# A change to a kernel

A Trainium2 kernel in raw Bass. Each change is traced through the code before it is run; then its result is given, and at the end why.

## The reference

~~~python
import numpy as np
import jax
import jax.numpy as jnp
def _softmax(x, axis=-1):
    return jax.nn.softmax(x, axis=axis)
def _gelu(x):
    return jax.nn.gelu(x, approximate=True)
def _silu(x):
    return jax.nn.silu(x)
def _sigmoid(x):
    return jax.nn.sigmoid(x)
def _layernorm(x, axis=-1, eps=1e-05):
    m = jnp.mean(x, axis=axis, keepdims=True)
    v = jnp.var(x, axis=axis, keepdims=True)
    return (x - m) / jnp.sqrt(v + eps)
def _scatter_add(tgt, idx, src, axis=0):
    return tgt.at[idx].add(src)
def _segment_sum(src, seg, n):
    return jax.ops.segment_sum(src, seg, n)
kernel_name = 'mk_adj_preln_d2_adj_r2_67c38e'
def setup_inputs(seed: int=0):
    np.random.seed(seed)
    _w = jnp.asarray
    def _rec_inputs():
        import jax
        import jax.numpy as jnp
        _gk = jax.random.key(seed)
        x = -0.006082 + 1.001 * jax.random.normal(jax.random.fold_in(_gk, 1), (8192, 64), jnp.float32)
        _w = (1.0 + jnp.arange(8192, dtype=jnp.float32)) ** (-0.5)
        _w = _w / _w.mean()
        _pij = jnp.clip(0.000244141 * _w[:, None] * _w[None, :], 0.0, 1.0)
        _a = jax.random.uniform(jax.random.fold_in(_gk, 2), (8192, 8192)) < _pij
        adj = _a.astype(jnp.int32)
        return (x, adj)
    x, adj = _rec_inputs()
    def _L0_gnn_setup():
        import jax, jax.numpy as jnp
        import numpy as np
        ALPHA = 0.2
        NEG_INF = -9000000000000000.0
        key = jax.random.key(seed)
        k1, k2, k3, k4 = jax.random.split(key, 4)
        N, F_IN, F_OUT = (512, 64, 64)
        h = jax.random.normal(k1, (N, F_IN), dtype=jnp.float32)
        adj = jax.random.randint(k2, (N, N), 0, 2, dtype=jnp.int32)
        lim_W = 1.414 * np.sqrt(6.0 / (F_IN + F_OUT))
        W = jax.random.uniform(k3, (F_IN, F_OUT), minval=-lim_W, maxval=lim_W, dtype=jnp.float32)
        lim_a = 1.414 * np.sqrt(6.0 / (2 * F_OUT + 1))
        a = jax.random.uniform(k4, (2 * F_OUT, 1), minval=-lim_a, maxval=lim_a, dtype=jnp.float32)
        return {'h': h, 'adj': adj, 'W': W, 'a': a}
    _L0_gnn_all = _L0_gnn_setup()
    _L0_gnn_in = {k: v for k, v in _L0_gnn_all.items() if k in ('W', 'a')}
    del _L0_gnn_all
    def _L1_gnn_setup():
        import jax, jax.numpy as jnp
        import numpy as np
        ALPHA = 0.2
        MASK_VAL = -9000000000000000.0
        key = jax.random.key(seed)
        k1, k2, k3 = jax.random.split(key, 3)
        N, D = (4096, 64)
        h = jax.random.normal(k1, (N, D), dtype=jnp.float32)
        adj = jax.random.randint(k2, (N, N), 0, 2, dtype=jnp.int32)
        a = jax.random.normal(k3, (2 * D, 1), dtype=jnp.float32) * (1.414 / np.sqrt(D))
        return {'h': h, 'adj': adj, 'a': a}
    _L1_gnn_all = _L1_gnn_setup()
    _L1_gnn_in = {k: v for k, v in _L1_gnn_all.items() if k in ('a',)}
    del _L1_gnn_all
    return {'x': x, 'adj': adj, 'L0_gnn_W': _L0_gnn_in['W'], 'L0_gnn_a': _L0_gnn_in['a'], 'L1_gnn_a': _L1_gnn_in['a']}
def reference(x, adj, L0_gnn_W, L0_gnn_a, L1_gnn_a):
    import jax
    import jax.numpy as jnp
    def _L0_gnn_ref(h, adj, W, a):
        import jax, jax.numpy as jnp
        import numpy as np
        ALPHA = 0.2
        NEG_INF = -9000000000000000.0
        F_OUT = W.shape[1]
        Wh = h @ W
        a1, a2 = (a[:F_OUT, 0], a[F_OUT:, 0])
        e = (Wh @ a1)[:, None] + (Wh @ a2)[None, :]
        e = jax.nn.leaky_relu(e, negative_slope=ALPHA)
        scores = jnp.where(adj > 0, e, jnp.float32(NEG_INF))
        attention = jax.nn.softmax(scores, axis=1)
        h_prime = attention @ Wh
        return jax.nn.elu(h_prime)
    def _L1_gnn_ref(h, adj, a):
        import jax, jax.numpy as jnp
        import numpy as np
        ALPHA = 0.2
        MASK_VAL = -9000000000000000.0
        D = h.shape[1]
        wh1 = h @ a[:D, :]
        wh2 = h @ a[D:, :]
        e = wh1 + wh2.T
        e = jnp.where(e > 0, e, ALPHA * e)
        scores = jnp.where(adj > 0, e, MASK_VAL)
        attention = jax.nn.softmax(scores, axis=1)
        h_prime = attention @ h
        return jax.nn.relu(h_prime)
    h = jnp.maximum(_layernorm(x, axis=-1), 0.0)
    x = x + _L0_gnn_ref(h, adj, L0_gnn_W, L0_gnn_a)
    h = jnp.maximum(_layernorm(x, axis=-1), 0.0)
    x = x + _L1_gnn_ref(h, adj, L1_gnn_a)
    return x
_drawn_inputs = setup_inputs
def setup_inputs(seed=0):
    import zlib
    import numpy as np
    out = dict(_drawn_inputs(seed))
    spreads = {}
    factors = {}
    for name, (base, spread) in spreads.items():
        noise = np.random.default_rng([zlib.crc32(name.encode()), seed]).standard_normal(out[name].shape)
        drawn = base * np.exp(spread * noise) if base else spread * noise
        out[name] = jnp.asarray(drawn.astype(out[name].dtype))
    for name, factor in factors.items():
        out[name] = (out[name] * factor).astype(out[name].dtype)
    return out
~~~

## The kernel

This version passes the check below. Parts that the changes do not touch are left out, as marked.

~~~python
import concourse.bass as bass
from concourse import mybir
from contextlib import ExitStack
F32 = mybir.dt.float32
F16 = mybir.dt.float16
I32 = mybir.dt.int32
U32 = mybir.dt.uint32
I16 = mybir.dt.int16
ALU = mybir.AluOpType
ACT = mybir.ActivationFunctionType
AX = mybir.AxisListType
P = 128
ALPHA = 0.2
EPS = 1e-5
MASKED = -9.0e15
# ... lines 16 to 20 left out
SEG = 4
RING = 4
HEAD_UNITS = [
# ... lines 24 to 27 left out
HEAD = len(HEAD_UNITS)
# ... lines 29 to 38 left out
    out, at = [], 0
# ... lines 40 to 46 left out
def take_steps(t):
    rounds, units, levels = word_rounds_of(t), len(units_of(t)), levels_of(t)
# ... lines 49 to 52 left out
class Tile:
    def __init__(self, t, i=0):
        def so_far(of, tiles=None, per_turn=RING):
            return sum(of(k) for k in (range(t) if tiles is None else tiles)) + i * (per_turn * of(t))
        self.static, self.t = t, i * RING + t
        self.par, self.ring = t % 2, t % RING
        self.pair = i * (RING // 2) + t // 2
        self.units, self.chunks, self.groups = units_of(t), chunks_of(t), groups_of(t)
        self.segments, self.levels = segments_of(t), levels_of(t)
        self.slots = 8 * sum(r for r, _ in self.units)
        self.chunk = so_far(chunks_of)
        self.unit = so_far(lambda k: len(units_of(k)))
        self.segment = so_far(lambda k: len(segments_of(k)))
        self.group = so_far(groups_of)
        self.group_static = sum(groups_of(k) for k in range(t))
        self.ring_chunks = so_far(chunks_of, range(t % RING, t, RING), 1)
        self.take_step = so_far(take_steps)
        self.score_step = so_far(score_steps)
    def groups_until(self, back):
        return self.group - sum(groups_of(k) for k in range(self.static - back + 1, self.static))
class Window:
    def __init__(self, s, i, tiles):
        self.s, self.i, self.tiles = s, i, tiles
    def back(self, k):
        return Tile(self.s - k, self.i) if 0 <= self.s - k < self.tiles else None
def each_step(eng, tiles, lag, step, start=0):
    first = -(-(HEAD + lag) // RING) * RING
# ... lines 80 to 86 left out
def gat_kernel(nc, x_d, adj_d, w_d, a0_d, a1_d, out_d):
    N, D = x_d.shape
# ... lines 89 to 93 left out
    NU = sum(len(units_of(t)) for t in range(NT))
# ... lines 95 to 110 left out
    with ctx:
        def sb(name, shape, dt=F32):
            return ctx.enter_context(nc.sbuf_tensor(name, shape, dt))
        def sem(name):
            return ctx.enter_context(nc.semaphore(name))
        def by_tile(ap, width=D):
            return ap.rearrange("p (t d) -> p t d", d=width)
# ... lines 118 to 120 left out
        table3 = by_tile(table[:, :], R)
        x_all = sb("x_all", [P, SZ])
        x3 = by_tile(x_all[:, :])
        agg = sb("agg", [P, SZ])
        agg3 = by_tile(agg[:, :])
        big_scores = agg[:, SZ - C0 * P:SZ]
# ... lines 127 to 132 stand in the diff
        select = sb("select", [SEG, SEG * P])
        room = sb("room", [P, NU])
        eps = sb("eps", [P, 1])
        keys = sb("keys", [P, WORDS])
# ... lines 137 to 150 left out
        total = sb("total", [P, 1])
        place = sb("place", [P, KMAX + EMAX], F16)
        edge_f = sb("edge_f", [P, C0])
        missed = sb("missed", [P, NT])
        count_all = sb("count_all", [P, NU])
        first_all = sb("first_all", [P, NU])
        middle = sb("middle", [P, NU])
        half_count = sb("half_count", [P, NU])
        reach = sb("reach", [P, NU])
        index_all = sb("index_all", [P, NCH], U32)
        fault = sb("fault", [P, 4])
        flag = sb("flag", [1, 1], I32)
        index = [sb(f"index{r}", [P, C0 if r == 0 else CMAX], U32) for r in range(RING)]
        rows = [sb(f"rows{r}", [P, (C0 if r == 0 else CMAX) * RG]) for r in range(RING)]
        s2T = sb("s2T", [SEG, P])
        slope = sb("slope", [P, SEG * P])
        mask = sb("mask", [P, SEG * P])
        leaky = sb("leaky", [P, SEG * P])
# ... lines 169 to 171 left out
        den = sb("den", [P, RING])
        no_edge = sb("no_edge", [P, 2])
        rec = sb("rec", [P, 2])
        acc = sb("acc", [P, RING * D])
        acc3 = by_tile(acc[:, :])
# ... lines 177 to 180 left out
        pair_a, pair_b = sb("pair_a", [P, 2 * D]), sb("pair_b", [P, 2 * D])
        pair_s = sb("pair_s", [P, 4])
        root2 = sb("root2", [P, 2])
        stats = sb("stats", [P, 2 * 6])
        aggr = sb("aggr", [P, 4])
# ... lines 186 to 205 left out
        consts, dve_c = sem("consts_made"), sem("dve_const_step")
# ... lines 207 to 213 left out
        gates = sem("gate")
# ... lines 215 to 217 left out
        pool_1, pool_2, pool_3 = sem("pool_sum_step"), sem("pool_x_step"), sem("pool_h_step")
# ... lines 219 to 221 left out
        pool_m = sem("reach_made")
        class Table:
            def __init__(self, n):
                def s(name):
                    return sem(f"{name}_t{n}")
                self.n, self.layer = n, {0: 0, 2: 0, 3: 1}[n]
                self.step, self.act, self.var, self.root, self.h = (
                    s("dve_step"), s("act_step"), s("var_made"), s("root_made"), s("h_made"))
                self.wT_ps, self.wT, self.wa_ps, self.wa = s("wT_ps"), s("wT"), s("wa_ps"), s("wa")
                self.hT_ps, self.hT, self.rows_ps, self.rows = s("hT_ps"), s("hT"), s("rows_ps"), s("rows")
                self.mean_ps, self.mean, self.stored = s("mean_ps"), s("mean"), s("stored")
        class Attention:
            def __init__(self, n):
                def s(name):
                    self.signals.append(sem(f"{name}_{n}"))
                    return self.signals[-1]
                self.n, self.signals = n, []
                self.index_copied, self.rows_in = s("index_copied"), [s(f"rows_in{r}") for r in range(RING)]
                self.s2T_turned, self.s2T_made, self.s2_spread = s("s2T_turned"), s("s2T_made"), s("s2_spread")
                self.slope_made, self.distance_made, self.s2_read = (
                    s("slope_made"), s("distance_made"), s("s2_read"))
                self.masked, self.dve, self.shifted, self.probs = (
                    s("masked"), s("dve_score_step"), s("shifted"), s("probs_made"))
                self.turned, self.turned_copied, self.group_summed = (
                    s("turned"), s("turned_copied"), s("group_summed"))
                self.copied = s("sums_copied")
        class Dense:
            def __init__(self, n, spare=None):
                def s(name):
                    return spare.signals.pop() if spare else sem(f"dense_{name}_{n}")
                self.n = n
                self.s2, self.adj, self.dve, self.shifted, self.probs = (
                    s("s2"), s("adj_in"), s("dve_step"), s("shifted"), s("probs"))
                self.turned, self.copied, self.summed, self.done = s("turned"), s("copied"), s("summed"), s("done")
                self.post, self.neg, self.exp, self.x_in, self.x_out = s("post"), s("neg"), s("exp"), s("x_in"), s("x_out")
        first_table, dense_tables = Table(0), [Table(2), Table(3)]
        layers = [Attention(0), Attention(1)]
# ... lines 259 to 271 stand in the diff
        def gate(eng):
            eng.sem_inc(gates, 1)
        def col(ap, at, n=1):
            return ap[:, bass.ds(at, n)]
        def tiles_of(ap3, t, n=1):
            return ap3[:, bass.ds(t, n), :]
# ... lines 278 to 283 left out
        def rows_dma(eng, to_dram, ap_d, ap3, s):
            for part, view in ((slice(0, HEAD), head_of(ap_d)), (slice(HEAD, NT), tail_of(ap_d))):
                a, b = (view, ap3[:, part, :]) if to_dram else (ap3[:, part, :], view)
                eng.dma_start(a, b).then_inc(s, 16)
# ... lines 288 to 292 left out
        def _(sp):
            def load_tile(w):
                cur = w.back(0)
                if cur:
                    if cur.static >= 2:
                        sp.wait_ge(casts, cur.t * 2 - 2)
                    src = adj_head[w.s] if w.s < HEAD else adj_tail[w.i * RING + (w.s - HEAD)]
                    sp.dma_start(adj[cur.par][:, :], src).then_inc(adj_in[cur.par], 16)
                done = w.back(12)
                if done and w.s % 2 == 0:
                    sp.wait_ge(row_made, done.pair + 1)
# ... lines 304 to 339 left out
            with sp.If(dense < 1):
                def store(w):
                    done = w.back(3)
                    if done and w.s % RING == RING - 1:
                        sp.wait_ge(out_pairs, done.pair + 2)
# ... lines 345 to 347 left out
                        else:
                            dst = tail_of(out_d)[:, bass.ds(w.i * RING + (done.static - HEAD), RING), :]
                        sp.dma_start(dst, src).then_inc(out_in, 16)
                each_step(sp, NT, 3, store)
                sp.wait_ge(out_in, NT // RING * 16)
            with sp.If(dense > 0):
                rows_dma(sp, False, x_d, x3, x_again)
                for L, B in zip(dense_layers, dense_tables):
                    dense_loads(L, B)
                    sp.wait_ge(L.post, 1)
                    if L.n == 0:
                        rows_dma(sp, False, x_d, by_tile(x_b), L.x_in)
# ... lines 360 to 368 left out
        def _(pool):
            G = nc.gpsimd
            def make_consts():
                G.memset(identity[:, :], 0.0).then_inc(consts, 1)
                G.memset(before[:, :], 1.0).then_inc(consts, 1)
                pool.wait_ge(consts, 2)
                G.affine_select(out=identity[:, :], in_=identity[:, :], compare_op=ALU.not_equal, fill=1.0,
                                base=0, pattern=[[-1, P]], channel_multiplier=1).then_inc(consts, 1)
                G.affine_select(out=before[:, :], in_=before[:, :], compare_op=ALU.is_gt, fill=0.0,
                                base=0, pattern=[[1, P]], channel_multiplier=-1).then_inc(consts, 1)
                G.iota(word_no[:, :], [[1, WORDS]], base=-OFFSET, channel_multiplier=0,
                       allow_small_or_imprecise_dtypes=True).then_inc(consts, 1)
# ... lines 381 to 386 stand in the diff
                G.tensor_copy(index[cur.ring][:, 0:cur.chunks], col(index_all, cur.chunk, cur.chunks)
                              ).then_inc(L.index_copied, 1)
                pool.wait_ge(L.index_copied, cur.t + 1)
                gate(pool)
                for c in range(cur.chunks):
                    G.indirect_dma_start(
                        rows[cur.ring][:, c * RG:(c + 1) * RG], None, table_d[L.n],
                        bass.IndirectOffsetOnAxis(ap=index[cur.ring][:, c:c + 1], axis=0)
# ... lines 395 to 416 stand in the diff
                                mean_row[0][:, :].unsqueeze(1).to_broadcast(wide), ALU.mult
                                ).then_inc(pool_1, 1)
                c.n = 2
                c.wait()
# ... lines 421 to 447 stand in the diff
            def step(w):
                if w.back(1):
                    reach_of(w.back(1))
# ... lines 451 to 468 left out
            with pool.If(dense < 1):
                pool.wait_ge(pair_out, NT // 2 * 16)
                each_step(pool, NT, RING, step2)
        @block.scalar
        def _(act):
            A = nc.scalar
            def roots(B, k, n):
                at = slice(k * (NT // n), (k + 1) * (NT // n))
                act.wait_ge(B.var, k + 1)
                A.activation(stat[:, NT:2 * NT][:, at], stat[:, 0:NT][:, at], ACT.Ln, bias=eps[:, :]
# ... lines 479 to 487 left out
            def make_table(B, quads):
                for q in quads:
# ... lines 490 to 495 left out
                    if B.layer == 0:
                        A.copy(table3[:, four, :], by_tile(rows_ps[q % 2][:, 0:4 * R], R)).then_inc(B.rows, 1)
                    else:
                        A.copy(table3[:, four, D:R], by_tile(rows_ps[q % 2][:, 0:8], 2)).then_inc(B.rows, 1)
            def mean(B):
                act.wait_ge(B.mean_ps, 1)
                A.copy(mean_row[B.layer][:, :], sum_ps[:, 0:D]).then_inc(B.mean, 1)
            def cast(cur, h):
                if h == 0:
                    act.wait_ge(adj_in[cur.par], cur.pair * 16 + 16)
# ... lines 506 to 509 left out
                gate(act)
                A.activation(signs[h][:, :], adj[cur.par][:, h * HALF:(h + 1) * HALF], ACT.Sign,
                             accum_out=degree[cur.par][:, h:h + 1]).then_inc(casts, 1)
            def probs(L, t):
                act.wait_ge(L.shifted, t.t + 1)
                if t.static >= RING:
                    if L.n == 0:
                        act.wait_ge(recs, t.pair - 1)
                    else:
                        act.wait_ge(out_pairs, t.pair - 1)
                gate(act)
                sc = scores_of(t)
                A.activation(sc, sc, ACT.Exp, bias=shift[t.par][:, :],
                             accum_out=den[:, t.ring:t.ring + 1]).then_inc(L.probs, 1)
            def copy_s2(L, t, k):
                n = t.segments[k][3]
                act.wait_ge(L.s2T_turned, t.segment + (k + 1))
                A.copy(s2T[0:n, :], s2T_ps[0:n, 0:P]).then_inc(L.s2T_made, 1)
            def slopes(L, t, k):
                u, c0, e0, n = t.segments[k]
                g, w = t.segment + k, n * P
                if t.static or k:
                    act.wait_ge(L.masked, g)
                act.wait_ge(L.s2_spread, g + 1)
                gate(act)
                A.activation(slope[:, 0:w], s2_ps[:, 0:w], ACT.Identity, bias=col(s1_slope[L.n], t.t),
                             scale=ALPHA).then_inc(L.slope_made, 1)
                A.activation(mask[:, 0:w], edge_no[:, KMAX + e0:KMAX + e0 + w], ACT.Abs,
                             bias=col(middle, t.unit + u)).then_inc(L.distance_made, 1)
            def copy_turned(L, t):
                for k in range(t.groups):
                    chunks, buffer = place_of_group(t, k)
                    n = len(chunks) * P
                    act.wait_ge(L.turned, t.group + (k + 1))
                    if t.group_static + k >= 2:
                        act.wait_ge(L.group_summed, t.group + k - 1)
                    gate(act)
                    A.copy(buffer[:, 0:n], turned_ps[:, 0:n]).then_inc(L.turned_copied, 1)
# ... lines 548 to 569 stand in the diff
                    act.wait_ge(neg_made, a.pair + 1)
                    A.activation(pair_b[:, :], pair_b[:, :], ACT.Exp).then_inc(exp_made, 1)
                if w.s % 2 and w.back(7):
                    a = w.back(7)
                    act.wait_ge(var_made, a.pair + 1)
                    if a.static >= 2:
                        act.wait_ge(pool_3, a.pair * 9)
                    gate(act)
                    A.activation(root2[:, :], aggr[:, :].rearrange("p (t v) -> p t v", v=2)[:, :, 1],
                                 ACT.Ln, bias=eps[:, :]).then_inc(act_r, 1)
                    act.wait_ge(act_r, a.pair + 1)
                    A.activation(root2[:, :], root2[:, :], ACT.Exp, scale=-0.5).then_inc(root_made, 1)
            def step2(w):
                L = layers[1]
                cur, t1 = w.back(0), w.back(1)
                if cur:
                    copy_s2(L, cur, 0)
                if t1:
                    probs(L, t1)
                if cur:
                    slopes(L, cur, 0)
                    for k in range(1, len(cur.segments)):
                        copy_s2(L, cur, k)
                        slopes(L, cur, k)
                if t1:
                    copy_turned(L, t1)
            def dense_attend(L):
                with act.Fori(0, NT) as i:
                    act.wait_ge(L.shifted, i + 1)
                    gate(act)
                    A.activation(dense_scores, dense_scores, ACT.Exp, bias=shift[0][:, :],
                                 accum_out=den[:, 0:1]).then_inc(L.probs, 1)
# ... lines 602 to 608 left out
            first = Window(0, 0, NT).back(0)
# ... lines 610 to 628 left out
            with act.If(dense > 0):
                for L, B in zip(dense_layers, dense_tables):
# ... lines 631 to 634 left out
                    mean(B)
# ... lines 636 to 640 left out
        def _(dve):
            V = nc.vector
            def make_consts():
                c = Steps(dve, dve_c)
                c.inc(V.memset(eps[:, :], EPS))
                c.inc(V.memset(mean_of[:, :], 1.0 / N))
                at = 0
                for t in range(HEAD):
                    for _, chunks in units_of(t):
# ... lines 650 to 656 stand in the diff
                    c.inc(V.tensor_scalar(weights[:, b * P:(b + 1) * P], identity[:, :], float(1 << b),
                                          None, ALU.mult))
                c.wait()
                return c.n
            def normalise(B, k, n, src3, centred3, square3, out3):
                at, m = slice(k * (NT // n), (k + 1) * (NT // n)), NT // n
                c = Steps(dve, B.step, 12 * k)
                var, _, y, z, mean = (stat[:, j * NT:(j + 1) * NT][:, at] for j in range(5))
                wide = (P, m, D)
                src, centred, square, out = (a[:, at, :] for a in (src3, centred3, square3, out3))
                c(V.tensor_reduce(mean, src, AX.X, ALU.add))
                c(V.tensor_scalar(mean, mean, 1.0 / D, None, ALU.mult))
                c(V.tensor_tensor(centred, src, mean.unsqueeze(2).to_broadcast(wide), ALU.subtract))
                c(V.tensor_tensor(square, centred, centred, ALU.mult))
                c(V.tensor_reduce(var, square, AX.X, ALU.add))
                V.tensor_scalar(var, var, 1.0 / D, None, ALU.mult).then_inc(B.var, 1)
                dve.wait_ge(B.var, k + 1)
                c(V.tensor_scalar(mean, var, EPS, None, ALU.add))
                dve.wait_ge(B.root, k + 1)
                c(V.tensor_tensor(z, y, y, ALU.mult))
                c(V.tensor_tensor(z, z, mean, ALU.mult))
                c(V.tensor_scalar(z, z, -0.5, 1.5, ALU.mult, ALU.add))
                c(V.tensor_tensor(z, y, z, ALU.mult))
                c(V.tensor_tensor(centred, centred, z.unsqueeze(2).to_broadcast(wide), ALU.mult))
# ... lines 681 to 683 left out
            def take(cur):
                c = Steps(dve, dve_t, cur.take_step)
# ... lines 686 to 720 left out
                c.wait()
# ... lines 722 to 738 left out
                if cur.static >= 2:
                    dve.wait_ge(edged, cur.unit - len(units_of(cur.static - 1)))
# ... lines 741 to 746 left out
                c.wait()
# ... lines 748 to 753 left out
                V.scalar_tensor_tensor(out=col(missed, cur.t), in0=d[:, 0:1], scalar=d[:, 1:2],
                                       in1=found_n, op0=ALU.add, op1=ALU.subtract).then_inc(counted, 1)
                assert c.n == take_steps(cur.static), (cur.static, c.n, take_steps(cur.static))
            def index_of(t):
                dve.wait_ge(edged, t.unit + len(t.units))
# ... lines 759 to 762 left out
                V.tensor_reduce(edge_f[:, 0:n], e, AX.X, ALU.add).then_inc(dve_i, 1)
                dve.wait_ge(dve_i, t.t + 1)
                V.tensor_scalar(col(index_all, t.chunk, n), edge_f[:, 0:n], float(-WORDS), 0.0, ALU.add,
                                ALU.max).then_inc(indexed, 1)
            def place_of(cur):
                nu = len(cur.units)
                dve.wait_ge(summed, cur.t + 1)
                V.tensor_copy(col(first_all, cur.unit, nu), starts_ps[:, 0:nu]).then_inc(firsts, 1)
                dve.wait_ge(firsts, cur.t + 1)
                for u, (r, chunks) in enumerate(cur.units):
                    if cur.static or u:
                        dve.wait_ge(edged, cur.unit + u)
                    V.tensor_scalar(place[:, 0:8 * r + chunks * P],
                                    edge_no[:, KMAX - 8 * r:KMAX + chunks * P],
                                    col(first_all, cur.unit + u), None, ALU.is_equal).then_inc(placed, 1)
            def score(L, cur):
                c = Steps(dve, L.dve, cur.score_step)
                sc = scores_of(cur)
                for k, (u, c0, e0, n) in enumerate(cur.segments):
                    g, w = cur.segment + k, n * P
                    dve.wait_ge(L.slope_made, g + 1)
                    V.scalar_tensor_tensor(out=leaky[:, 0:w], in0=s2_ps[:, 0:w], scalar=col(s1[L.n], cur.t),
                                           in1=slope[:, 0:w], op0=ALU.add, op1=ALU.max
                                           ).then_inc(L.s2_read, 1)
                    dve.wait_ge(L.distance_made, g + 1)
                    c.inc(V.tensor_scalar(mask[:, 0:w], mask[:, 0:w], col(reach, cur.unit + u), MASKED,
                                          ALU.is_gt, ALU.mult))
                    if k == 0 and cur.static >= 2:
                        dve.wait_ge(L.turned, cur.groups_until(2))
                    dve.wait_ge(L.s2_read, g + 1)
                    c.wait()
                    gate(dve)
                    V.tensor_tensor_reduce(
                        out=sc[:, c0 * P:c0 * P + w], in0=leaky[:, 0:w], in1=mask[:, 0:w], scale=1.0,
                        scalar=FLOOR, op0=ALU.add, op1=ALU.max, accum_out=top[:, k:k + 1]
# ... lines 798 to 800 left out
                if len(cur.segments) > 1:
                    m = top[:, 7:8]
                    c(V.tensor_reduce(m, top[:, 0:len(cur.segments)], AX.X, ALU.max))
                if cur.static >= 2:
                    dve.wait_ge(L.probs, cur.t - 1)
                V.tensor_scalar(shift[cur.par][:, :], m, -1.0, None, ALU.mult).then_inc(L.shifted, 1)
                dve.wait_ge(L.shifted, cur.t + 1)
                assert c.n == score_steps(cur.static) - 0, (cur.static, c.n)
            def copy_sum(L, t):
                dve.wait_ge(L.group_summed, t.group + t.groups)
                if L.n == 0 and t.static >= RING:
                    dve.wait_ge(neg_made, t.pair - 1)
                V.tensor_copy(acc3[:, t.ring:t.ring + 1, :], sum_ps[:, 0:D].unsqueeze(1)
                              ).then_inc(L.copied, 1)
            def reciprocals(a, s, pairs_done):
                d = den[:, a.ring:a.ring + 2]
                c = Steps(dve, s, pairs_done * 2)
                c(V.tensor_scalar(no_edge[:, :], d, 0.5, None, ALU.is_lt))
                c(V.tensor_tensor(rec[:, :], d, no_edge[:, :], ALU.add))
            def variance(a):
                dve.wait_ge(x1_made, a.pair + 1)
                if a.static >= 2:
                    dve.wait_ge(pool_3, a.pair * 9)
# ... lines 824 to 829 stand in the diff
            def dot(a):
                dve.wait_ge(h_made, a.pair + 1)
                for k in range(2):
                    for j, out in enumerate((s1[1][:, bass.ds(a.t + k, 1)],
                                             table3[:, bass.ds(a.t + k, 1), D])):
                        ins = V.scalar_tensor_tensor(
                            out=dots[:, :].unsqueeze(1), in0=table3[:, bass.ds(a.t + k, 1), 0:D], scalar=1.0,
                            in1=a_row[:, j * D:(j + 1) * D].unsqueeze(1), op0=ALU.mult, op1=ALU.mult,
                            accum_out=out)
                        if (k, j) == (1, 1):
                            ins.then_inc(row_made, 1)
                            dve.wait_ge(row_made, a.pair + 1)
                        else:
                            ins.then_inc(dve_d, 1)
                            dve.wait_ge(dve_d, a.pair * 3 + (2 * k + j + 1))
            def step(w):
# ... lines 846 to 854 left out
                if w.s % 2 and w.back(5):
                    a = w.back(5)
                    if a.static >= 2:
                        dve.wait_ge(neg_made, a.pair)
                    reciprocals(a, dve_r, a.pair)
# ... lines 860 to 866 left out
            def judge():
                c = Steps(dve, dve_f)
                dve.wait_ge(counted, NT)
                dve.wait_ge(firsts, NT)
                c.inc(V.tensor_reduce(fault[:, 0:1], missed[:, :], AX.X, ALU.max,
                                      apply_absolute_value=True))
                c(V.tensor_tensor(half_count[:, :], first_all[:, :], count_all[:, :], ALU.add))
                c(V.tensor_tensor(half_count[:, :], half_count[:, :], room[:, :], ALU.subtract))
                c.inc(V.tensor_reduce(fault[:, 1:2], half_count[:, :], AX.X, ALU.max))
                c(V.memset(fault[:, 3:4], 1.0))
                V.tensor_scalar(fault[:, 2:3], fault[:, 0:1], fault[:, 1:2], 0.0, ALU.max, ALU.is_gt
                                ).then_inc(fault_made, 1)
                dve.wait_ge(fault_sum, 1)
                V.tensor_scalar(flag[0:1, 0:1], edges_ps[0:1, 256:257], 0.0, None, ALU.is_gt
                                ).then_inc(flag_made, 1)
                dve.wait_ge(flag_made, 1)
            out_step = sem("dve_out_step")
            def finish(a):
                wide = (P, 2, D)
                c = Steps(dve, out_step, a.pair * 6)
                c.wait() if a.static else None
                reciprocals(a, out_step, a.pair * 3)
                c.n = 2
                c(V.reciprocal(rec[:, :], rec[:, :]))
                c.inc(V.tensor_tensor(by_tile(pair_a[:, :]), acc3[:, a.ring:a.ring + 2, :],
                                      rec[:, :].unsqueeze(2).to_broadcast(wide), ALU.mult))
                c(V.tensor_tensor(by_tile(pair_b[:, :]), no_edge[:, :].unsqueeze(2).to_broadcast(wide),
                                  mean_row[1][:, :].unsqueeze(1).to_broadcast(wide), ALU.mult))
                c(V.tensor_tensor(pair_a[:, :], pair_a[:, :], pair_b[:, :], ALU.add))
                x = tiles_of(x3, a.t, 2)
                V.scalar_tensor_tensor(out=x, in0=by_tile(pair_a[:, :]), scalar=0.0, in1=x, op0=ALU.max,
                                       op1=ALU.add).then_inc(out_pairs, 1)
                dve.wait_ge(out_pairs, a.pair + 1)
# ... lines 900 to 908 left out
            def dense_attend(L):
# ... lines 910 to 912 left out
                with dve.Fori(0, NT) as i:
# ... lines 914 to 936 left out
                    c.wait()
                    dve.sem_inc(L.done, 1)
                    assert c.n == per_tile, c.n
            def dense_divide(L, c):
# ... lines 941 to 944 left out
                wide = (P, NT, D)
# ... lines 946 to 960 left out
            with dve.If(dense > 0):
                dve.wait_ge(x_again, 32)
                normalise(dense_tables[0], 0, 1, x3, by_tile(centred_b), by_tile(square_b), agg3)
                for L, B in zip(dense_layers, dense_tables):
                    dve.wait_ge(B.mean, 1)
# ... lines 966 to 979 left out
                    else:
                        dve.wait_ge(L.x_in, 16)
                        V.scalar_tensor_tensor(out=agg[:, :], in0=agg[:, :], scalar=0.0, in1=x_b,
                                               op0=ALU.max, op1=ALU.add).then_inc(L.x_out, 1)
        @block.tensor
        def _(pe):
# ... lines 986 to 1010 left out
            def mean(B):
# ... lines 1012 to 1016 left out
            def words_of(cur, h):
                pe.wait_ge(casts, cur.t * 2 + (h + 1))
                if h == 0 and cur.static >= 2:
                    pe.wait_ge(counted, cur.t - 1)
                for b in range(BITS // 2):
                    bit = h * (BITS // 2) + b
                    last = T.matmul(packed[cur.par][:, :], weights[:, bit * P:(bit + 1) * P],
                                    signs[h][:, b * WORDS:(b + 1) * WORDS], start=(bit == 0),
                                    stop=(bit == BITS - 1))
                last.then_inc(packs, 1)
# ... lines 1027 to 1031 left out
            def pack_edges(t):
                slot, chunk = 0, 0
                for u, (r, chunks) in enumerate(t.units):
                    pe.wait_ge(placed, t.unit + (u + 1))
                    for c in range(chunks):
                        at = 2 * (chunk + c)
                        for k in range(8 * r):
                            src = 8 * r - k + c * P
                            last = T.matmul(edges_ps[:, at:at + 2], place[:, src:src + P],
                                            values[t.par][:, 2 * (slot + k):2 * (slot + k) + 2],
                                            start=(k == 0), stop=(k == 8 * r - 1))
                    last.then_inc(edged, 1)
                    slot += 8 * r
                    chunk += chunks
            def turn_s2(L, t, k):
                u, c0, e0, n = t.segments[k]
                if k == 0:
                    pe.wait_ge(L.rows_in[t.ring], (t.ring_chunks + t.chunks) * 16)
# ... lines 1050 to 1053 left out
            def spread_s2(L, t, k):
                n = t.segments[k][3]
                pe.wait_ge(L.s2T_made, t.segment + (k + 1))
                if t.static or k:
                    pe.wait_ge(L.s2_read, t.segment + k)
                for c in range(n):
                    last = T.matmul(s2_ps[:, c * P:(c + 1) * P], select[0:n, c * P:(c + 1) * P],
                                    s2T[0:n, :], start=True, stop=True)
                last.then_inc(L.s2_spread, 1)
            def turn_probs(L, t, k):
                if k == 0:
                    pe.wait_ge(L.probs, t.t + 1)
                if t.static or k:
                    pe.wait_ge(L.turned_copied, t.group + k)
                chunks, _ = place_of_group(t, k)
                sc = scores_of(t)
                for c in chunks:
                    last = T.transpose(turned_ps[:, (c % 4) * P:(c % 4 + 1) * P],
                                       sc[:, c * P:(c + 1) * P], identity[:, :])
                last.then_inc(L.turned, 1)
            def sum_rows(L, t):
                for k in range(t.groups):
                    if k:
                        turn_probs(L, t, k)
# ... lines 1078 to 1081 left out
                    for c in chunks:
                        last = T.matmul(sum_ps[:, 0:D], buffer[:, (c % 4) * P:(c % 4 + 1) * P],
                                        rows[t.ring][:, c * RG:c * RG + D], start=(c == 0),
                                        stop=(c == t.chunks - 1))
                    last.then_inc(L.group_summed, 1)
# ... lines 1087 to 1111 stand in the diff
                cur, t1 = w.back(0), w.back(1)
                if cur:
                    turn_s2(L, cur, 0)
                    spread_s2(L, cur, 0)
                if t1:
                    turn_probs(L, t1, 0)
                if cur:
                    for k in range(1, len(cur.segments)):
                        turn_s2(L, cur, k)
                        spread_s2(L, cur, k)
                if t1:
                    sum_rows(L, t1)
# ... lines 1124 to 1127 left out
            def dense_attend(L):
                with pe.Fori(0, NT) as i:
                    pe.wait_ge(L.probs, i + 1)
                    for q in range(NT // 4):
# ... lines 1132 to 1135 left out
                        pe.wait_ge(L.copied, i * (NT // 4) + (q + 1))
                        for k in range(4):
                            c = 4 * q + k
                            last = T.matmul(sum_ps[:, 0:D], probsT[0][:, k * P:(k + 1) * P],
# ... lines 1140 to 1146 stand in the diff
            first = Window(0, 0, NT).back(0)
            pe.wait_ge(dve_c, 3 + sum(len(units_of(t)) for t in range(HEAD)) + 1 + BITS)
            words_of(first, 0)
            words_of(first, 1)
            make_table(B, range(NT // 8, NT // 4), PIECES)
            mean(B)
            pe.wait_ge(B.mean, 1)
            each_step(pe, NT, 8, step)
            pe.wait_ge(fault_made, 1)
            T.matmul(edges_ps[0:1, 256:257], fault[:, 2:3], fault[:, 3:4], start=True, stop=True
# ... lines 1157 to 1159 left out
            with pe.If(dense < 1):
                pe.wait_ge(pool_3, NT // 2 * 9)
# ... lines 1162 to 1167 left out
            with pe.If(dense > 0):
                for L, B in zip(dense_layers, dense_tables):
# ... lines 1170 to 1173 left out
                    mean(B)
                    pe.wait_ge(B.mean, 1)
# ... lines 1176 to 1188 left out
~~~

## The check

Each version is built for the chip and then run in the instruction-level simulator with its race detector on. The run must end, and the outputs must be finite and agree with the reference within bounds. A version can fail by a data race, a semaphore race, a deadlock, NaN or inf, wrong values, a read of memory that it has not written, or a refusal by the build. The simulator fills memory that was never written with NaN and refuses most reads of bytes that still belong to an earlier tile.

## Change 1, to the kernel above

~~~diff
--- before.py
+++ after.py
@@ -127,6 +127,7 @@
         identity = sb("identity", [P, P])
         weights = sb("weights", [P, BITS * P], F16)
         before = sb("before", [P, P])
+        halves, quarters = (sb(n, [P, len(HEAD_UNITS[0])]) for n in ("halves", "quarters"))
         mean_of = sb("mean_of", [P, P])
         word_no = sb("word_no", [P, WORDS])
         edge_no = sb("edge_no", [P, KMAX + EMAX], I16)
@@ -259,13 +260,15 @@
         dense_layers = [Dense(0, layers[1]), Dense(1)]
         block = ctx.enter_context(nc.Block())
         class Steps:
-            def __init__(self, eng, s, base=0):
-                self.eng, self.s, self.base, self.n = eng, s, base, 0
+            def __init__(self, eng, s, base=0, gated=False):
+                self.eng, self.s, self.base, self.n, self.gated = eng, s, base, 0, gated
             def inc(self, ins):
                 self.n += 1
                 ins.then_inc(self.s, 1)
             def wait(self):
                 self.eng.wait_ge(self.s, self.base + self.n)
+                if self.gated:
+                    gate(self.eng)
             def __call__(self, ins):
                 self.inc(ins)
                 self.wait()
@@ -381,6 +384,8 @@
                 G.iota(edge_no[:, :], [[1, KMAX + EMAX]], base=-KMAX, channel_multiplier=0,
                        allow_small_or_imprecise_dtypes=True).then_inc(consts, 1)
                 G.memset(h_sum[:, :], 0.0).then_inc(consts, 1)
+                G.memset(halves[:, :], 0.5).then_inc(consts, 1)
+                G.memset(quarters[:, :], 0.25).then_inc(consts, 1)
             def gather(L, cur):
                 if cur.static >= RING:
                     pool.wait_ge(L.group_summed, cur.groups_until(RING))
@@ -395,22 +400,24 @@
                     ).then_inc(L.rows_in[cur.ring], 16)
             def reach_of(cur):
                 n = len(cur.units)
-                count = col(count_all, cur.unit, n)
+                c = Steps(pool, pool_m, cur.t * 4, gated=True)
+                count, first, half, mid, far = (
+                    col(a, cur.unit, n) for a in (count_all, first_all, half_count, middle, reach))
                 pool.wait_ge(firsts, cur.t + 1)
-                G.tensor_scalar(col(half_count, cur.unit, n), count, -0.5, 0.5, ALU.mult, ALU.add
-                                ).then_inc(pool_m, 1)
-                G.tensor_scalar(col(reach, cur.unit, n), count, 0.5, -0.25, ALU.mult, ALU.add
-                                ).then_inc(pool_m, 1)
-                pool.wait_ge(pool_m, cur.t * 3 + 2)
-                G.tensor_tensor(col(middle, cur.unit, n), col(half_count, cur.unit, n),
-                                col(first_all, cur.unit, n), ALU.subtract).then_inc(pool_m, 1)
+                gate(pool)
+                c(G.tensor_tensor(half, count, halves[:, 0:n], ALU.mult))
+                c.inc(G.tensor_tensor(far, half, quarters[:, 0:n], ALU.subtract))
+                c(G.tensor_tensor(mid, halves[:, 0:n], half, ALU.subtract))
+                c.inc(G.tensor_tensor(mid, mid, first, ALU.subtract))
             def sums(a):
-                c = Steps(pool, pool_1, a.pair * 3)
+                c = Steps(pool, pool_1, a.pair * 3, gated=True)
                 wide = (P, 2, D)
                 r = a.ring
                 pool.wait_ge(recs, a.pair + 1)
+                gate(pool)
                 if a.static >= 2:
                     pool.wait_ge(pool_3, a.pair * 9)
+                    gate(pool)
                 G.tensor_tensor(by_tile(pair_a[:, :]), acc3[:, r:r + 2, :],
                                 rec[:, :].unsqueeze(2).to_broadcast(wide), ALU.mult).then_inc(pool_1, 1)
                 G.tensor_tensor(by_tile(pair_b[:, :]), no_edge[:, :].unsqueeze(2).to_broadcast(wide),
@@ -421,27 +428,29 @@
                 c(G.tensor_tensor(pair_a[:, :], pair_a[:, :], pair_b[:, :], ALU.add))
                 G.tensor_scalar(pair_b[:, :], pair_a[:, :], 0.0, None, ALU.min).then_inc(neg_made, 1)
             def residual(a):
-                c = Steps(pool, pool_2, a.pair * 3)
+                c = Steps(pool, pool_2, a.pair * 3, gated=True)
                 pool.wait_ge(exp_made, a.pair + 1)
+                gate(pool)
                 c.inc(G.tensor_scalar(pair_b[:, :], pair_b[:, :], -1.0, None, ALU.add))
                 c(G.tensor_scalar(pair_a[:, :], pair_a[:, :], 0.0, None, ALU.max))
                 c(G.tensor_tensor(pair_a[:, :], pair_a[:, :], pair_b[:, :], ALU.add))
                 G.tensor_tensor(tiles_of(x3, a.t, 2), by_tile(pair_a[:, :]), tiles_of(x3, a.t, 2), ALU.add
                                 ).then_inc(x1_made, 1)
             def normal(a):
-                c = Steps(pool, pool_3, a.pair * 9)
-                v, z = pair_s[:, 0:2], pair_s[:, 2:4]
-                var = aggr[:, :].rearrange("p (t v) -> p t v", v=2)[:, :, 1]
+                c = Steps(pool, pool_3, a.pair * 9, gated=True)
+                v, z, wide = pair_s[:, 0:2], pair_s[:, 2:4], (P, 2, D)
+                mean, var = (aggr[:, :].rearrange("p (t v) -> p t v", v=2)[:, :, k] for k in range(2))
                 pool.wait_ge(root_made, a.pair + 1)
+                gate(pool)
+                c.inc(G.tensor_tensor(by_tile(pair_a[:, :]), tiles_of(x3, a.t, 2),
+                                      mean.unsqueeze(2).to_broadcast(wide), ALU.subtract))
                 c.inc(G.tensor_scalar(v, var, EPS, None, ALU.add))
                 c(G.tensor_tensor(z, root2[:, :], root2[:, :], ALU.mult))
                 c(G.tensor_tensor(z, z, v, ALU.mult))
                 c(G.tensor_scalar(z, z, -0.5, 1.5, ALU.mult, ALU.add))
                 c(G.tensor_tensor(z, z, root2[:, :], ALU.mult))
-                for k in range(2):
-                    c.inc(G.tensor_scalar(pair_a[:, k * D:(k + 1) * D], x3[:, bass.ds(a.t + k, 1), :],
-                                          aggr[:, 2 * k:2 * k + 1], z[:, k:k + 1], ALU.subtract, ALU.mult))
-                c.wait()
+                c(G.tensor_tensor(by_tile(pair_a[:, :]), by_tile(pair_a[:, :]),
+                                  z.unsqueeze(2).to_broadcast(wide), ALU.mult))
                 c(G.tensor_scalar(pair_a[:, :], pair_a[:, :], 0.0, None, ALU.max))
                 G.tensor_copy(table3[:, bass.ds(a.t, 2), 0:D], by_tile(pair_a[:, :])).then_inc(h_made, 1)
                 c(G.tensor_tensor(h_sum[:, :], h_sum[:, :], pair_a[:, :], ALU.add))
@@ -548,22 +557,17 @@
             def step(w):
                 L = layers[0]
                 cur, t3, t4 = w.back(0), w.back(3), w.back(4)
-                if t4:
-                    probs(L, t4)
                 if cur and w.s:
                     cast(cur, 0)
-                if t3:
-                    copy_s2(L, t3, 0)
-                if cur and w.s:
                     cast(cur, 1)
                 if t3:
-                    act.wait_ge(pool_m, t3.t * 3 + 3)
+                    act.wait_ge(pool_m, t3.t * 4 + 4)
                     gate(act)
-                    slopes(L, t3, 0)
-                    for k in range(1, len(t3.segments)):
+                    for k in range(len(t3.segments)):
                         copy_s2(L, t3, k)
                         slopes(L, t3, k)
                 if t4:
+                    probs(L, t4)
                     copy_turned(L, t4)
                 if w.s % 2 == 0 and w.back(6):
                     a = w.back(6)
@@ -650,7 +654,7 @@
                         c.inc(V.memset(room[:, at:at + 1], float(chunks * P)))
                         at += 1
                 c.inc(V.memset(room[:, at:NU], float(TAIL_UNITS[0][1] * P)))
-                dve.wait_ge(consts, 7)
+                dve.wait_ge(consts, 9)
                 c.inc(V.tensor_copy(select[:, :].rearrange("k (c p) -> k c p", p=P),
                                     identity[0:SEG, 0:SEG].unsqueeze(2).to_broadcast((SEG, SEG, P))))
                 for b in range(BITS):
@@ -824,6 +828,7 @@
                 for k in range(2):
                     V.bn_stats(stats[:, 6 * k:6 * k + 6], x3[:, bass.ds(a.t + k, 1), :]).then_inc(dve_v, 1)
                 dve.wait_ge(dve_v, a.pair * 3 + 2)
+                gate(dve)
                 V.bn_aggr(aggr[:, 0:2], stats[:, 0:6]).then_inc(dve_v, 1)
                 V.bn_aggr(aggr[:, 2:4], stats[:, 6:12]).then_inc(var_made, 1)
                 dve.wait_ge(var_made, a.pair + 1)
@@ -1087,25 +1092,21 @@
             def step(w):
                 L = layers[0]
                 cur, t1, t3, t4 = (w.back(k) for k in (0, 1, 3, 4))
+                if cur and w.s:
+                    words_of(cur, 0)
+                    words_of(cur, 1)
                 if t3:
                     turn_s2(L, t3, 0)
-                if cur and w.s:
-                    words_of(cur, 0)
+                    spread_s2(L, t3, 0)
                 if t1:
                     starts(t1)
-                if t3:
-                    spread_s2(L, t3, 0)
-                if t4:
-                    turn_probs(L, t4, 0)
-                if cur and w.s:
-                    words_of(cur, 1)
+                    pack_edges(t1)
                 if t3:
                     for k in range(1, len(t3.segments)):
                         turn_s2(L, t3, k)
                         spread_s2(L, t3, k)
-                if t1:
-                    pack_edges(t1)
                 if t4:
+                    turn_probs(L, t4, 0)
                     sum_rows(L, t4)
             def step2(w):
                 L = layers[1]
@@ -1140,7 +1141,7 @@
                                             table3[:, c, 0:D], start=(c == 0), stop=(c == NT - 1))
                     last.then_inc(L.summed, 1)
             B = first_table
-            pe.wait_ge(consts, 7)
+            pe.wait_ge(consts, 9)
             pe.wait_ge(w_in, 6 * 16)
             turn_weights(B)
             make_table(B, range(0, NT // 8), PIECES)
~~~

### Trace

1. The hunks, in order.
   - SBUF gains `halves` and `quarters`, each `[P, len(HEAD_UNITS[0])]`.
   - `Steps` gains `gated`, which adds an increment of `gates` after each wait.
   - Pool's `make_consts` gains two memsets, so `consts` totals 9.
   - `reach_of` is rewritten over `half_count`, `reach`, `middle` and `pool_m`, with 4 steps per tile.
   - `sums` and `residual` gain gates.
   - `normal` subtracts the mean into `pair_a` first, then multiplies by `z`; it still uses `pool_3`.
   - ACT `step`: both casts first, slopes next, `probs` afterwards.
   - DVE waits for `consts` 9 and gains a gate in `variance`.
   - PE `step`: both `words_of` first, `pack_edges(t1)` before the later segments of t3, `turn_probs` late. PE waits for `consts` 9.

2. Does `consts` reach 9? The printed increments are two memsets, two `affine_select`, two `iota`, the `h_sum` memset and two new memsets: 2+2+2+1+2 = 9. DVE's own count is unchanged. PE's `dve_c` total is `eps`, `mean_of`, the head rooms, the tail room, `select` and BITS, which equals 3 + head units + 1 + BITS.

3. Who writes `halves` before Pool reads it? Pool's memset and Pool's later read need an order, since the Trainium skill's GPSIMD page says consecutive Pool instructions are not a barrier between cores. `reach_of` waits for `firsts >= cur.t + 1`. DVE makes that increment after `dve.wait_ge(consts, 9)`, so the memsets have completed. The index is `0:n` with n the unit count; width `len(HEAD_UNITS[0])` covers tile 0. The other head unit lists are left out. The printed lines name `C0` separately as tile 0's larger chunk count, so nothing shows a wider tile.

4. `reach_of` values and counts. Tile 0: half = count/2 makes 1 and is waited for. far = half − 0.25 makes 2; mid = 0.5 − half makes 3, then wait 3; mid − first makes 4. Tile 10 has base 40 and ends at 44; tile 63 has base 252 and ends at 256. ACT waits for `t3.t * 4 + 4`: 4, 44 and 256. The old formulas were reach = 0.5·count − 0.25 and middle = 0.5 − 0.5·count − first, so the results match. DVE reads `reach` after `distance_made`, which ACT issues after that wait. Can `judge` overwrite `half_count` while Pool still reads it? The last tile's score waits for `slope_made`, issued after `pool_m` 256, so the earlier readers are finished.

5. `normal`. Increments: subtraction 1, v 2, z 3 then wait 3, z·v 4, Newton 5, times root 6, multiply 7, max 8, `h_sum` 9. Pair 0 ends at 9, pair 15 at 144, pair 31 at 288, agreeing with `NT // 2 * 9`. `mean` takes columns 0 and 2 of `aggr`, as the old scalar operands did. Does the early write of `pair_a` meet `residual`'s last read? `x1_made` rises after that read; DVE's variance waits for it, then `var_made`, then ACT's `root_made`, then Pool. The chain holds. DVE's next `aggr` write waits for `pool_3 >= a.pair * 9`. All operands are SBUF, and the broadcast has the same form as that of `rec`.

6. `gated` steps. `gates` has no printed waiter, so its added increments cannot satisfy a wait early. `gate` is a closure defined before these bodies run. In `sums`, `c.n = 2` and the wait are intact, so the third step is still base + 3.

7. ACT order at s=3, t3=0, no t4. Casts of tile 3 come first, then `pool_m` 4, `copy_s2` and slopes. At s=4, t3=1 and t4=0: slopes(1) needs `masked` for tile 0's segments, from DVE's previous step. Does score(1) need `probs(0)`, which now comes later? It waits for `probs` only from static 2, with `cur.t - 1`. For tile 2 (s=5) that is 1, made at s=4. For tile 30 it is 29, covering tile 28, made one step earlier. The `turned` wait also names tile t−2. No cycle there.

8. Does moving `cast` before `probs` remove an order on `degree[par]` or `signs[h]`? `cast(cur)` overwrites what `take(cur-2)` read. The old wait for `shifted` may have helped transitively. The direct waits of `cast` besides `adj_in` are lines 506 to 509, left out. PE's `counted >= cur.t - 1` in `words_of` protects `packed`. Nothing printed shows an exposed access, and this remains open.

9. PE order. `words_of` needs only the casts, now first on ACT. `spread_s2(t3,0)` needs `s2T_made`, after the casts, and `s2_read` of the previous tile. `turn_probs(t4)` and `copy_turned(t4)` are last on both queues. Per group they alternate turned, copied, summed as before. `turned_ps` is protected by `turned_copied`.

10. `pack_edges(t1)` now precedes `spread_s2(t3, k>=1)`. It waits for `placed`, from DVE's `place_of(t1)`. Could DVE be inside `score(t3)` then, waiting for `slope_made` of segment 1? At s=3, tile 0 has several segments. If DVE's step scores t3 before placing t1, PE waits for DVE and DVE for PE: a hang. If DVE places first, `place_of(t1)` needs `starts(t1)` and `edged`, both reachable on PE, and the new order is free. DVE's step lines 846 to 854 are left out, so this is not decided. When DVE places first, the new order also suits tiles of several units, whose `place_of` waits for `edged` between units.

11. PSUM banks. `starts(t1)` now follows `spread_s2(t3,0)`, hence follows ACT's copy of `s2T_ps`, which narrows that overlap. Later-segment `turn_s2` follows `pack_edges`, whose `placed` wait orders it behind DVE's reads of `starts_ps`. The bank layout is left out.

12. Weighing. The arithmetic, the counts and the new constants close. The riskiest new access is Pool's read of `halves`, closed by `pool.wait_ge(firsts, cur.t + 1)` behind `dve.wait_ge(consts, 9)`. A possible hang from step 10 ranks first among the faults and depends on an unseen order; the printed lines establish no cycle. The forecast is a pass, with deadlock as the main alternative.

Verdict before the run: it passes the check (chance of passing: 68 in 100).

### Result

The version passed the check.

## Why change 1 passed

A near version gave wrong values:

~~~text
output 0 (8192, 64): relative error 6.396e-01 (under 2e-2 is asked for); farthest at (4502, 39): -0.12546849250793457 for 5.732545852661133
~~~

From that version to this one (the hunks that bear on the fault; 9 others are left out):

~~~diff
--- before.py
+++ after.py
@@ -400,13 +400,14 @@
                     ).then_inc(L.rows_in[cur.ring], 16)
             def reach_of(cur):
-                n, r = len(cur.units), cur.ring
+                n = len(cur.units)
                 c = Steps(pool, pool_m, cur.t * 4, gated=True)
+                count, first, half, mid, far = (
+                    col(a, cur.unit, n) for a in (count_all, first_all, half_count, middle, reach))
                 pool.wait_ge(firsts, cur.t + 1)
                 gate(pool)
-                c(G.tensor_tensor(half_count[r][:, 0:n], col(count_all, cur.unit, n), halves[:, 0:n], ALU.mult))
-                c(G.tensor_tensor(middle[r][:, 0:n], half_count[r][:, 0:n], col(first_all, cur.unit, n),
-                                  ALU.subtract))
-                c.inc(G.tensor_scalar(middle[r][:, 0:n], middle[r][:, 0:n], 0.5, None, ALU.add))
-                c.inc(G.tensor_scalar(reach[r][:, 0:n], half_count[r][:, 0:n], -0.25, None, ALU.add))
+                c(G.tensor_tensor(half, count, halves[:, 0:n], ALU.mult))
+                c.inc(G.tensor_tensor(far, half, quarters[:, 0:n], ALU.subtract))
+                c(G.tensor_tensor(mid, halves[:, 0:n], half, ALU.subtract))
+                c.inc(G.tensor_tensor(mid, mid, first, ALU.subtract))
             def sums(a):
                 c = Steps(pool, pool_1, a.pair * 3, gated=True)
@@ -544,5 +545,5 @@
                              scale=ALPHA).then_inc(L.slope_made, 1)
                 A.activation(mask[:, 0:w], edge_no[:, KMAX + e0:KMAX + e0 + w], ACT.Abs,
-                             bias=middle[t.ring][:, u:u + 1]).then_inc(L.distance_made, 1)
+                             bias=col(middle, t.unit + u)).then_inc(L.distance_made, 1)
             def copy_turned(L, t):
                 for k in range(t.groups):
~~~

The place that could most easily have broken is the sign in `reach_of`. An edge slot e must be kept exactly when it lies in first to first + count − 1. ACT forms |e + middle| through `bias=col(middle, t.unit + u)`, and DVE masks where this exceeds `reach`. So `middle` must be 0.5 − count/2 − first, with reach count/2 − 0.25.

`c(G.tensor_tensor(mid, halves[:, 0:n], half, ALU.subtract))` followed by `mid, mid, first, ALU.subtract` gives that value. For count 4 and first 10, middle is −11.5 and reach 1.75. Slots 10 to 13 lie at most 1.5 away, and slots 9 and 14 lie 2.5 away.

The near version subtracted `first_all` from `half_count` and added 0.5. That gives +count/2 − first + 0.5, here −7.5. Slots 10 to 13 then lie 2.5 to 5.5 away and are masked, while slots 6 to 9 are kept. Every real edge is lost and foreign slots enter the softmax. The result is finite and wrong, which fits the relative error of 6.396e-01; the message names no line. This arithmetic, from the code, is enough by itself to give wrong values. No run isolates the near version's ring buffers or queue order.

On a chip. No chip run of this version is shown, and a pass in the simulator leaves that open.

The trace in hindsight. The forecast was right. Step 4 decided it by comparing the new formulas with the old ones, though step 12 ranked the read of `halves` as riskier than the sign.

Step 9 is false in "`words_of` needs only the casts": for h 0 and static 2 or more it also waits for `counted` at `cur.t - 1`. Its "last on both queues" is false for ACT, where the `Exp` for `w.back(6)` and the `Ln` and `Exp` for `w.back(7)` follow `copy_turned`.

Step 3 stretches the GPSIMD page: its warning is about partitions that a different core wrote, and the memsets and the reads of `halves` and `quarters` both start at partition 0 and cover the same 128 partitions, so each core reads what it wrote itself. The order through `firsts` is there all the same.

Steps 3, 4 (the place of `judge`), 7, 8, 10 and 11 rest partly on left-out lines; step 10's "tile 0 has several segments" is a guess. The pass settles, for the simulator, the hang of step 10 and the access doubt of step 8.

To carry over. When a fused multiply-add is split into tensor operations with constant tiles, expand the new sequence to its closed form and test it with one small count and start, the sign of each term included.
